# A change to a kernel

A Trainium2 kernel in Tile for eight cores. Each change is traced through the code before it is run; then its result is given, and at the end why.

## The inputs

From the reference program:

~~~python
kernel_name = 'mk_hybrid_d1_jaxref_r8_8b4b0c'
~~~

The reference program's inputs, by name, type and shape, before any split over the cores:

~~~text
L0_attn_a_query: bfloat16 [4, 512, 256]
L0_attn_a_key: bfloat16 [2, 256, 256]
L0_attn_a_value: bfloat16 [2, 256, 256]
L0_attn_a_Wqkv: bfloat16 [768, 256]
L0_attn_a_Wproj: bfloat16 [256, 256]
L0_attn_a_bproj: bfloat16 [256]
L0_attn_b_Wq: bfloat16 [256, 2048]
L0_attn_b_Wk: bfloat16 [256, 2048]
L0_attn_b_Wv: bfloat16 [256, 2048]
L0_attn_b_Wb: bfloat16 [256, 16]
L0_attn_b_bb: bfloat16 [16]
L0_attn_b_Wg: bfloat16 [256, 2048]
L0_attn_b_Wo: bfloat16 [2048, 256]
L0_attn_b_qconv_w: bfloat16 [2048, 4]
L0_attn_b_qconv_b: bfloat16 [2048]
L0_attn_b_kconv_w: bfloat16 [2048, 4]
L0_attn_b_kconv_b: bfloat16 [2048]
L0_attn_b_qn_w: bfloat16 [128]
L0_attn_b_qn_b: bfloat16 [128]
L0_attn_b_kn_w: bfloat16 [128]
L0_attn_b_kn_b: bfloat16 [128]
L0_ffn_w1: bfloat16 [256, 256]
L0_ffn_w3: bfloat16 [256, 256]
L0_ffn_w2: bfloat16 [256, 256]
L0_ffn_wr: bfloat16 [8, 256]
~~~

## The kernel

This version passes the check below. Parts that the changes do not touch are left out, as marked.

~~~python
import numpy as np
import ml_dtypes
from concourse import mybir, bass
from concourse.libnrt import PhysicalAddress, get_dma_mask_from_physical, logical_to_physical_core_id
from concourse.kernels.custom_comms.operand import DstId, remote_transfer
BF = mybir.dt.bfloat16
F32 = mybir.dt.float32
ACT = mybir.ActivationFunctionType
ALU = mybir.AluOpType
AX = mybir.AxisListType
GROUPS = [list(range(8))]
EPS = 1e-5
def input_shard_spec():
    return {
        "L0_attn_b_Wq": (None, "hbm"),
        "L0_attn_b_Wk": (None, "hbm"),
        "L0_attn_b_Wv": (None, "hbm"),
        "L0_attn_b_Wg": (None, "hbm"),
        "L0_attn_b_Wo": ("hbm", None),
        "L0_attn_b_Wb": (None, "hbm"),
        "L0_attn_b_bb": ("hbm",),
        "L0_attn_b_qconv_w": ("hbm", None),
# ... lines 23 to 53 left out
def kernel(tc, ins, outs):
# ... lines 55 to 58 left out
    V, S, G, T = nc.vector, nc.scalar, nc.gpsimd, nc.tensor
    pid = nc.partition_id()
    half = pid % 2
    bq = pid // 2
    def const(arr, name):
        return nc.inline_tensor(np.ascontiguousarray(arr), name=name)
    ident_np = np.eye(128, dtype=np.float32)
    selrow_np = np.zeros((128, 4, 128), np.float32)
    selk_np = np.zeros((128, 4, 128), np.float32)
    msk_np = np.zeros((128, 4), np.float32)
    for h in range(4):
        selrow_np[[h, 4 + h, 8 + h], h, :] = 1.0
        selk_np[h, h, :] = 1.0
        msk_np[4 + h, h] = 1.0
    tri_np = np.triu(np.ones((128, 128), np.float32))
    flag_np = np.zeros((8, 2), np.float32)
    flag_np[0, 0] = 1.0
    flag_np[0:2, 1] = 1.0
# ... lines 77 to 81 left out
    with es:
        cst = es.enter_context(tc.sbuf_pool(name="cst", bufs=1))
        wk = es.enter_context(tc.sbuf_pool(name="wk", bufs=2))
        esa = contextlib.ExitStack()
        pa_ = esa.enter_context(tc.sbuf_pool(name="pa", bufs=1))
        wraw = pa_.tile([96, 2, 256], BF, name="wraw")
        xall = pa_.tile([128, 8, 256], BF, name="xall")
        wqkv_d = ins["L0_attn_a_Wqkv"].rearrange("(j r) d -> j r d", j=4)
        def load_x(b, eng):
            eng.dma_start(out=xall[:, 2 * b:2 * b + 2, :],
                          in_=x[b, bass.ds(half * 256, 256), :].rearrange("(q p) d -> p q d", p=128))
        load_x(0, nc.sync)
        for a in range(2):
            nc.scalar.dma_start(out=wraw[:, a, :], in_=wqkv_d[2 * a:2 * a + 2, bass.ds(bq * 48, 48), :])
        for b in range(1, 4):
            load_x(b, nc.sync)
        ident = cst.tile([128, 128], BF, name="ident")
        G.memset(ident[:], 1.0)
        G.affine_select(out=ident[:], in_=ident[:], pattern=[[1, 128]], compare_op=ALU.is_equal, fill=0.0, base=0, channel_multiplier=-1)
        def load(name, shape, src, dt=BF, eng=None):
            t = cst.tile(shape, dt, name=name)
            (eng or nc.sync).dma_start(out=t[:], in_=src)
            return t
        wsmall = {}
        for nm, key in (("wproj", "L0_attn_a_Wproj"), ("w1", "L0_ffn_w1"), ("w3", "L0_ffn_w3"), ("w2", "L0_ffn_w2")):
            wsmall[nm] = load(nm + "_raw", [128, 2, 256], ins[key].rearrange("(k p) d -> p k d", p=128))
        wr_raw = load("wr_raw", [8, 256], ins["L0_ffn_wr"][:, :])
        cf = load("cf", [128, 260], c_f32[:], F32)
        projm, tri, msk = cf[:, 0:128], cf[:, 128:256], cf[:, 256:260]
        cw = cst.tile([128, 2, 8, 4], BF, name="cw")
        cb = cst.tile([128, 2, 8], BF, name="cb")
        for i, nm in ((1, "k"), (0, "q")):
            nc.sync.dma_start(out=cw[:, i, :, :], in_=ins[f"L0_attn_b_{nm}conv_w"].rearrange("(h p) t -> p h t", p=128))
        nv = cst.tile([128, 4], BF, name="nv")
        for i, nm in enumerate(("qn_w", "qn_b", "kn_w", "kn_b")):
            nc.sync.dma_start(out=nv[:, i:i + 1], in_=ins["L0_attn_b_" + nm][:].unsqueeze(1))
        xown = load("xown", [128, 2, 256], x.rearrange("b s d -> (b s) d")[bass.ds(pid * 256, 256), :].rearrange("(q p) d -> p q d", p=128))
        bproj = load("bproj", [128, 256], ins["L0_attn_a_bproj"][:].unsqueeze(0).broadcast_to([128, 256]))
        flags = load("flags", [128, 2], c_flag[bass.ds(pid, 1), :].broadcast_to([128, 2]), F32)
        bw = {}
        for nm in ("Wg", "Wk", "Wq"):
            bw[nm] = load(nm, [128, 2, 1024], ins["L0_attn_b_" + nm].rearrange("(k p) c -> p k c", p=128))
        for i, nm in ((1, "k"), (0, "q")):
            nc.sync.dma_start(out=cb[:, i, :], in_=ins[f"L0_attn_b_{nm}conv_b"][:].rearrange("(h p) -> p h", p=128),
                              allow_slow_non_contiguous=True)
        wb = load("wb", [128, 2, 8], ins["L0_attn_b_Wb"].rearrange("(k p) h -> p k h", p=128))
        bbr = load("bbr", [128, 8], ins["L0_attn_b_bb"][:].unsqueeze(0).broadcast_to([128, 8]))
        csel = load("csel", [128, 8, 128], c_sel[:])
        selrow, selk = csel[:, 0:4, :], csel[:, 4:8, :]
        bw["Wv"] = load("Wv", [128, 2, 1024], ins["L0_attn_b_Wv"].rearrange("(k p) c -> p k c", p=128))
        wo = load("wo", [128, 8, 256], ins["L0_attn_b_Wo"].rearrange("(h p) o -> p h o", p=128))
        pall1 = cst.tile([128, 8, 16], F32, name="pall1")
        pall2 = cst.tile([128, 8, 16], F32, name="pall2")
        xrows = cst.tile([8, 8, 256], F32, name="xrows")
        xT = cst.tile([128, 2, 2, 256], BF, name="xT")
        recv = cst.tile([128, 2, 512], BF, name="recv")
        kout = cst.tile([128, 8, 512], BF, name="kout")
        kvo = [pa_.tile([128, 2, 392], BF, name=f"kvo{i}") for i in range(2)]
        kvp = [pa_.tile([128, 2, 392], BF, name=f"kvp{i}") for i in range(2)]
        zeros = cst.tile([128, 272], BF, name="zeros")
        V.memset(zeros[:], 0.0)
        neghalf = cst.tile([128, 16], F32, name="neghalf")
        V.memset(neghalf[:], -0.5)
        epst = cst.tile([128, 1], F32, name="epst")
        V.memset(epst[:], EPS)
        onesb = cst.tile([128, 1], BF, name="onesb")
        V.memset(onesb[:], 1.0)
        onesf = cst.tile([128, 128], F32, name="onesf")
        G.memset(onesf[:], 1.0)
        half32 = cst.tile([128, 32], F32, name="half32")
# ... lines 152 to 156 left out
        def layernorm(src, n, dst, pool, tag):
            P = src(0).shape[0]
            st = pool.tile([P, n, 6], F32, name=tag + "_st")
            mv = pool.tile([P, n, 2], F32, name=tag + "_mv")
            rs = pool.tile([P, n, 1], F32, name=tag + "_rs")
            for i in range(n):
                V.bn_stats(out=st[:, i, :], in_=src(i))
                V.bn_aggr(out=mv[:, i, :], in_=st[:, i, :])
            V.tensor_scalar(out=rs[:], in0=mv[:, :, 1:2], scalar1=EPS, scalar2=None, op0=ALU.add)
            G.tensor_tensor(out=rs[:], in0=rs[:], in1=neghalf[:P, 0:n].unsqueeze(2), op=ALU.pow)
            for i in range(n):
                V.tensor_scalar(out=dst(i), in0=src(i), scalar1=mv[:, i, 0:1], scalar2=rs[:, i, :],
                                op0=ALU.subtract, op1=ALU.mult)
        qkt = [pa_.tile([128, 10, 128], BF, name=f"qkt{i}") for i in range(2)]
        for t in qkt:
            G.memset(t[:], 0.0)
        def kv_tile(b, own, n):
            t = (kvo if own else kvp)[b // 2][:, b % 2, :]
            return t[:, 128 * n:128 * n + 128], t[:, 256 + 68 * n:324 + 68 * n].rearrange("p (j e) -> p j e", e=17)
        for b in range(4):
            for n in range(2):
                G.memset(kv_tile(b, True, n)[1][:, :, 16:17], 1.0)
        ctxn = cst.tile([128, 2, 256], BF, name="ctxn")
        ctxT = cst.tile([128, 2, 256], BF, name="ctxT")
        x1 = cst.tile([128, 2, 256], F32, name="x1")
        QM = {}
        wT = {}
        esq = contextlib.ExitStack()
        psa = esq.enter_context(tc.psum_pool(name="psa", bufs=1))
        def tb(shape, dt=F32):
            return psa.tile(list(shape), dt, name="tb", bufs=2)
        esm = contextlib.ExitStack()
        esm.enter_context(tc.manual_schedule(engines={mybir.EngineType.PE, mybir.EngineType.Activation, mybir.EngineType.DVE, mybir.EngineType.Pool}))
        wsum = wk.tile([96, 2, 1], F32, name="wsum")
        V.reduce_sum(out=wsum[:], in_=wraw[:], axis=AX.X)
        V.tensor_scalar(out=wsum[:], in0=wsum[:], scalar1=1.0 / 256, scalar2=None, op0=ALU.mult)
        wcen = pa_.tile([96, 2, 256], BF, name="wcen")
        for a in range(2):
            V.tensor_scalar(out=wcen[:, a, :], in0=wraw[:, a, :], scalar1=wsum[:, a, :], scalar2=None, op0=ALU.subtract)
        pt = tb((128, 2, 192), BF)
        for a in range(2):
            for k in range(2):
                T.transpose(pt[:, k, 96 * a:96 * a + 96], wcen[:, a, 128 * k:128 * k + 128], ident[:96, :96])
        wqkvT = pa_.tile([128, 2, 192], BF, name="wqkvT")
        for c in range(3):
            V.tensor_copy(out=wqkvT[:, :, 64 * c:64 * c + 64].rearrange("p k (j e) -> p k j e", e=16),
                          in_=pt[:].rearrange("p k (j r) -> p k j r", r=48)[:, :, :, 16 * c:16 * c + 16])
        RS, XP = {}, {}
        def prep_x(b):
            pt = tb((128, 2, 2, 128), BF)
            for i in range(2):
                for k in range(2):
                    T.transpose(pt[:, k, i, :], xall[:, 2 * b + i, 128 * k:128 * k + 128], ident[:])
            XP[b] = pt
        def prep_stats(b):
            st = wk.tile([128, 2, 6], F32, name="lna_st")
            mv = wk.tile([128, 2, 2], F32, name="lna_mv")
            rs = wk.tile([128, 2, 1], F32, name="lna_rs")
            for i in range(2):
                V.bn_stats(out=st[:, i, :], in_=xall[:, 2 * b + i, :])
            for i in range(2):
                V.bn_aggr(out=mv[:, i, :], in_=st[:, i, :])
            V.tensor_scalar(out=rs[:], in0=mv[:, :, 1:2], scalar1=EPS, scalar2=None, op0=ALU.add)
            G.tensor_tensor(out=rs[:], in0=rs[:], in1=neghalf[:, 0:2].unsqueeze(2), op=ALU.pow)
            xg = wk.tile([128, 2, 256], BF, name="xg")
            V.tensor_copy(out=xg[:], in_=XP[b][:].rearrange("p k i t -> p k (i t)"))
            RS[b], XP[b] = rs, xg
        def q_blocks(qk, i):
            flat = qk[:].rearrange("p s c -> p (s c)")
            return flat[:, 128 * i:128 * i + 4 * 288].rearrange("p (j f) -> p j f", f=288)[:, :, 0:16]
        def prep_qkv(b):
            xg, qk = XP[b], qkt[b % 2]
            pk = tb((128, 2, 192))
            for i in range(2):
                for k in range(2):
                    T.matmul(pk[:, i, :], xg[:, k, 128 * i:128 * i + 128], wqkvT[:, k, :], start=k == 0, stop=k == 1)
            def src(c):
                return pk[:, :, 64 * c:64 * c + 64].rearrange("p i (j e) -> p i j e", e=16)
            r4 = RS[b][:].unsqueeze(3).broadcast_to([128, 2, 4, 16])
            V.tensor_tensor(out=qk[:, 8:10, :].rearrange("p i (j f) -> p i j f", f=32)[:, :, :, 0:16], in0=src(1), in1=r4, op=ALU.mult)
            for i in range(2):
                V.tensor_tensor(out=q_blocks(qk, i), in0=src(0)[:, i], in1=r4[:, i], op=ALU.mult)
            for i in range(2):
                V.tensor_tensor(out=kv_tile(b, True, i)[1][:, :, 0:16], in0=src(2)[:, i], in1=r4[:, i], op=ALU.mult)
        def prep_t(b):
            qk = qkt[b % 2]
            pt = tb((128, 2, 128), BF)
            for i in range(2):
                T.transpose(pt[:, i, :], qk[:, 8 + i, :], ident[:])
            V.tensor_copy(out=kvo[b // 2][:, b % 2, 0:256], in_=pt[:].rearrange("p i t -> p (i t)"))
            pt = tb((128, 8, 128), BF)
            for i in range(8):
                T.transpose(pt[:, i, :], qk[:, i, :], ident[:])
            QM[b] = pa_.tile([128, 8, 128], BF, name=f"QM{b}")
            V.tensor_copy(out=QM[b][:], in_=pt[:])
        rden = cst.tile([128, 4, 2, 4, 1], F32, name="rden")
        cpb = [psa.tile([128, 2, 2, 4, 17], F32, name=f"cps{i}") for i in range(2)]
        for t in cpb:
            T.matmul(t[:].rearrange("p b q j e -> p (b q j e)"), zeros[:, 0:128], zeros[:], start=True, stop=False, skip_group_check=True)
        CPS = [cpb[b // 2][:, b % 2] for b in range(4)]
        PE = {}
        units = [(b, own, n) for own in (True, False) for b in range(4) for n in range(2)]
        def u_scores(u):
            b, own, n = units[u]
            ps = psa.tile([128, 4, 256], F32, name="sps", bufs=2)
            for jp in range(2):
                T.matmul(ps[:, 2 * jp:2 * jp + 2, :], kv_tile(b, own, n)[0], QM[b][:, 4 * jp:4 * jp + 4, :], start=True, stop=True)
            pe = wk.tile([128, 4, 256], BF, name="pexp", bufs=3)
            S.activation(out=pe[:], in_=ps[:], func=ACT.Exp, scale=0.25)
            PE[u] = pe
        def u_values(u):
            b, own, n = units[u]
            for j in range(4):
                for q in range(2):
                    T.matmul(CPS[b][:, q, j, :], PE[u][:, j, 128 * q:128 * q + 128], kv_tile(b, own, n)[1][:, j, :],
                             start=False, stop=(not own and n == 1), skip_group_check=True)
        def normalise(b, cps):
            V.reciprocal(out=rden[:, b], in_=cps[:, :, :, 16:17])
            V.tensor_tensor(out=ctxn[:, :, 64 * b:64 * b + 64].rearrange("p q (j e) -> p q j e", e=16), in0=cps[:, :, :, 0:16],
                            in1=rden[:, b].broadcast_to([128, 2, 4, 16]), op=ALU.mult)
        def ctx_t(k, alloc):
            pt = alloc((128, 2, 128), BF)
            for q in range(2):
                T.transpose(pt[:, q, :], ctxn[:, q, 128 * k:128 * k + 128], ident[:])
            V.tensor_copy(out=ctxT[:, k, :], in_=pt[:].rearrange("p q t -> p (q t)"))
        def small_weight(nm):
            pt = tb((128, 2, 256), BF)
            for k in range(2):
                for o in range(2):
                    T.transpose(pt[:, k, 128 * o:128 * o + 128], wsmall[nm][:, o, 128 * k:128 * k + 128], ident[:])
            wT[nm] = cst.tile([128, 2, 256], BF, name=nm + "T")
            V.tensor_copy(out=wT[nm][:], in_=pt[:])
        def router_weight():
            pt = tb((128, 2, 8), BF)
            for k in range(2):
                T.transpose(pt[:, k, :], wr_raw[:, 128 * k:128 * k + 128], ident[:8, :8])
            V.tensor_copy(out=wrT[:], in_=pt[:])
        wrT = cst.tile([128, 2, 8], BF, name="wrT")
        cmat = cst.tile([128, 128], BF, name="cmat")
        gm = cst.tile([128, 4, 128], BF, name="gm")
        cbf = cst.tile([128, 2, 8], F32, name="cbf")
        diag = cst.tile([128, 2, 8, 4, 128], BF, name="diag")
        def constants_b():
            cwf = cst.tile([128, 2, 8, 4], F32, name="cwf")
            G.tensor_copy(out=cwf[:], in_=cw[:])
            nvf = cst.tile([128, 4], F32, name="nvf")
            G.tensor_copy(out=nvf[:], in_=nv[:])
            vec = cst.tile([128, 4], F32, name="vec")
            G.tensor_tensor(out=vec[:, 0:1], in0=nvf[:, 0:1], in1=nvf[:, 2:3], op=ALU.mult)
            G.tensor_tensor(out=vec[:, 1:2], in0=nvf[:, 2:3], in1=nvf[:, 1:2], op=ALU.mult)
            G.tensor_tensor(out=vec[:, 2:3], in0=nvf[:, 0:1], in1=nvf[:, 3:4], op=ALU.mult)
            pw = cst.tile([128, 128], F32, name="pw")
            G.tensor_scalar(out=pw[:], in0=projm, scalar1=vec[:, 0:1], scalar2=None, op0=ALU.mult)
            gvb = cst.tile([128, 128], F32, name="gvb")
            G.tensor_copy(out=gvb[:], in_=vec[:, 1:2].broadcast_to([128, 128]))
            bqb = cst.tile([128, 128], F32, name="bqb")
            G.tensor_copy(out=bqb[:], in_=nvf[:, 1:2].broadcast_to([128, 128]))
            pcm = tb((128, 260))
            def m(i):
                if i == 0:
                    T.matmul(pcm[:, 0:128], projm, pw[:], start=True, stop=True)
                elif i == 1:
                    T.matmul(pcm[:, 128:256], gvb[:], projm, start=True, stop=True)
                else:
                    T.matmul(pcm[:, 256:257], projm, vec[:, 2:3], start=True, stop=True)
                    T.matmul(pcm[:, 257:258], bqb[:], nvf[:, 3:4], start=True, stop=True)
            return nvf, cwf, pcm, m
        def constants_c(nvf, pcm):
            cms = cst.tile([128, 258], F32, name="cms")
            V.tensor_copy(out=cms[:], in_=pcm[:, 0:258])
            cadd = cst.tile([128, 2], F32, name="cadd")
            G.tensor_scalar(out=cadd[:], in0=cms[:, 256:258], scalar1=1.0 / 128, scalar2=None, op0=ALU.mult)
            G.tensor_scalar(out=cmat[:], in0=cms[:, 0:128], scalar1=cadd[:, 0:1], scalar2=None, op0=ALU.add)
            for h in range(4):
                G.tensor_scalar(out=gm[:, h, :], in0=cms[:, 128:256], scalar1=cadd[:, 1:2], scalar2=msk[:, h:h + 1],
                                op0=ALU.add, op1=ALU.mult)
            G.tensor_copy(out=cbf[:], in_=cb[:])
        tiles = [(h, i) for h in range(8) for i in (1, 0)]
        def diagonals(c):
            h, i = tiles[c]
            for t in range(4):
                V.tensor_scalar(out=diag[:, i, h, t, :], in0=ident[:], scalar1=cwf[:, i, h, t:t + 1], scalar2=None, op0=ALU.mult)
        xpb = cst.tile([128, 2, 256], F32, name="xpb")
        def send_kv(i, sem):
            p2p(cc, tc, sem,
                lambda r: [(r ^ 1, kvo[i][:].rearrange("p b c -> p (b c)"), kvp[i][:].rearrange("p b c -> p (b c)"), 8)],
                lambda r: None)
        for b in range(2):
            prep_x(b)
            prep_stats(b)
        prep_qkv(0)
        prep_t(0)
        for b in range(4):
            u_scores(2 * b)
            if b < 3:
                prep_qkv(b + 1)
            u_scores(2 * b + 1)
            u_values(2 * b)
            if b < 3:
                prep_t(b + 1)
            if b < 2:
                prep_x(b + 2)
                prep_stats(b + 2)
            if b == 1:
                send_kv(0, s_k0)
            if b == 2:
                send_kv(1, s_k1)
                cc.wait_inc(s_k0, 8, acquire=[kvp[0][:]])
                cc.wait_inc(s_k1, 8, acquire=[kvp[1][:]])
            if b < 3:
                u_values(2 * b + 1)
        for u in range(7, 16):
            if u + 1 < 16:
                u_scores(u + 1)
            if u == 7:
                nvf, cwf, pcm, cmm = constants_b()
            if u == 8:
                small_weight("wproj")
                cmm(0)
            if u == 9:
                small_weight("w1")
                cmm(1)
            if u == 10:
                small_weight("w3")
                cmm(2)
                constants_c(nvf, pcm)
            if u == 11:
                small_weight("w2")
                router_weight()
                V.tensor_tensor(out=xpb[:], in0=xown[:], in1=bproj[:].unsqueeze(1).broadcast_to([128, 2, 256]), op=ALU.add)
            if u == 13:
                ctx_t(0, tb)
            if 10 <= u < 15:
                diagonals(u - 10)
            u_values(u)
            if u >= 9 and u % 2 == 1:
                normalise((u - 8) // 2, CPS[(u - 8) // 2])
        ctx_t(1, tb)
        esq.close()
        esm.close()
        esa.close()
        pb = es.enter_context(tc.sbuf_pool(name="pb", bufs=1, reuse_waits="tile"))
        kx = pb.tile([128, 8, 512], BF, name="ks")
        qx = pb.tile([128, 8, 512], BF, name="qs")
        gx = pb.tile([128, 8, 512], BF, name="gs")
        vx = pb.tile([128, 4, 1024], BF, name="vs")
        ya = [pb.tile([128, 4, 128], BF, name=f"ya{g}") for g in range(2)]
        yb = [pb.tile([128, 4, 128], BF, name=f"yb{g}") for g in range(2)]
        ra = [pb.tile([128, 512], BF, name=f"ra{g}") for g in range(2)]
        rb = [pb.tile([128, 512], BF, name=f"rb{g}") for g in range(2)]
        pre = [pb.tile([128, 516], BF, name=f"pre{i}") for i in range(4)]
# ... lines 408 to 412 left out
        def bank(shape=(128, 512), dt=F32):
            return psb.tile(list(shape), dt, name="bk", bufs=8)
        es.enter_context(tc.manual_schedule(engines={mybir.EngineType.PE, mybir.EngineType.Activation, mybir.EngineType.DVE}))
        dummy = cst.tile([1, 1], F32, name="dummy")
        S.activation(out=dummy[:], in_=rden[0:1, 3, 1, 3, :], func=ACT.Silu)
        for q in range(2):
            po = bank((128, 256))
            for k in range(2):
                T.matmul(po[:], ctxT[:, k, 128 * q:128 * q + 128], wT["wproj"][:, k, :], start=k == 0, stop=k == 1)
            V.tensor_tensor(out=x1[:, q, :], in0=po[:], in1=xpb[:, q, :], op=ALU.add)
        def ln_t(xt, dst, tag):
            xnb = wk.tile([128, 2, 256], BF, name="ffx")
            layernorm(lambda i: xt[:, i, :], 2, lambda i: xnb[:, i, :], wk, tag)
            pt = bank((128, 2, 256), BF)
            for q in range(2):
                for k in range(2):
                    T.transpose(pt[:, k, 128 * q:128 * q + 128], xnb[:, q, 128 * k:128 * k + 128], ident[:])
            V.tensor_copy(out=dst[:], in_=pt[:])
        def ffn(xnT, mid=lambda: None):
            ph = bank((128, 2, 256))
            for o in range(2):
                for k in range(2):
                    T.matmul(ph[:, o, :], wT["w1"][:, k, 128 * o:128 * o + 128], xnT[:, k, :], start=k == 0, stop=k == 1)
            pl = bank((128, 2, 8))
            for q in range(2):
                for k in range(2):
                    T.matmul(pl[:, q, :], xnT[:, k, 128 * q:128 * q + 128], wrT[:, k, :], start=k == 0, stop=k == 1)
            h1 = wk.tile([128, 2, 256], BF, name="h1")
            S.activation(out=h1[:], in_=ph[:], func=ACT.Silu)
            m8 = wk.tile([128, 2, 8], F32, name="m8")
            for q in range(2):
                V.max(out=m8[:, q, :], in_=pl[:, q, :])
            dl = wk.tile([128, 2, 1], F32, name="dl")
            V.tensor_tensor(out=dl[:], in0=m8[:, :, 0:1], in1=m8[:, :, 1:2], op=ALU.subtract)
            th = wk.tile([128, 2, 1], F32, name="th")
            S.activation(out=th[:], in_=dl[:], func=ACT.Tanh, scale=0.5)
            g12 = wk.tile([128, 2, 2], F32, name="g12")
            V.tensor_scalar(out=g12[:, :, 0:1], in0=th[:], scalar1=0.5, scalar2=0.5, op0=ALU.mult, op1=ALU.add)
            V.tensor_scalar(out=g12[:, :, 1:2], in0=th[:], scalar1=-0.5, scalar2=0.5, op0=ALU.mult, op1=ALU.add)
            gk = wk.tile([128, 2, 2, 8], BF, name="gk")
            for q in range(2):
                for k in range(2):
                    V.tensor_scalar(out=gk[:, k, q, :], in0=pl[:, q, :], scalar1=m8[:, q, k:k + 1], scalar2=g12[:, q, k:k + 1],
                                    op0=ALU.is_equal, op1=ALU.mult)
            gt = wk.tile([128, 2, 8], BF, name="gt")
            V.tensor_tensor(out=gt[:], in0=gk[:, 0], in1=gk[:, 1], op=ALU.add)
            h2 = wk.tile([128, 2, 256], BF, name="h2")
            ph2 = bank((128, 2, 256))
            for q in range(2):
                for k in range(2):
                    T.matmul(ph2[:, q, :], h1[:, k, 128 * q:128 * q + 128], wT["w3"][:, k, :], start=k == 0, stop=k == 1)
            S.activation(out=h2[:], in_=ph2[:], func=ACT.Silu)
            mid()
            part = wk.tile([128, 2, 8], F32, name="fpart")
            pp = bank((128, 2, 8))
            for o in range(2):
                for q in range(2):
                    T.matmul(pp[:, o, :], h2[:, q, 128 * o:128 * o + 128], gt[:, q, :], start=q == 0, stop=q == 1)
            V.tensor_copy(out=part[:], in_=pp[:])
            return part
        def ffn_rows(pall):
            tot = wk.tile([128, 16], F32, name="tot")
            V.reduce_sum(out=tot[:], in_=pall[:].rearrange("p r c -> p c r"), axis=AX.X)
            totb = wk.tile([128, 2, 8], BF, name="totb")
            V.tensor_copy(out=totb[:], in_=tot[:].rearrange("p (o e) -> p o e", o=2))
            py = bank((8, 256))
            for k in range(2):
                T.matmul(py[:], totb[:, k, :], wT["w2"][:, k, :], start=k == 0, stop=k == 1)
            return py
        diagonals(5)
        def xmov(k):
            return xT[:, :, k, :]
        def gate(h):
            pg = bank()
            for k in range(2):
                T.matmul(pg[:], bw["Wg"][:, k, 128 * h:128 * h + 128], xmov(k), start=k == 0, stop=k == 1)
            S.activation(out=gx[:, h, :], in_=pg[:], func=ACT.Silu)
        def vproj(n, c):
            pv = bank()
            for k in range(2):
                T.matmul(pv[:], xT[:, n // 2, k, 128 * (n % 2):128 * (n % 2) + 128],
                         bw["Wv"][:, k, 512 * c:512 * c + 512], start=k == 0, stop=k == 1)
            V.tensor_copy(out=vx[:, n, 512 * c:512 * c + 512], in_=pv[:])
# ... lines 496 to 498 left out
        def stage_p(c):
            h, i = tiles[c]
            pp = bank()
            for k in range(2):
                T.matmul(pp[:], bw[wnm[i]][:, k, 128 * h:128 * h + 128], xmov(k), start=k == 0, stop=k == 1)
            V.tensor_copy(out=pre[c % 4][:, 4:516], in_=pp[:])
        xnT1 = cst.tile([128, 2, 256], BF, name="xnT1")
        ln_t(x1, xnT1, "lnf")
        xflat = xnT1[:].rearrange("p k t -> p (k t)")
        p2p(cc, tc, s_xt,
            lambda r: [(r, xflat, xT[:, r % 2, :, :].rearrange("p k t -> p (k t)"), 8),
                       (r ^ 1, xflat, xT[:, r % 2, :, :].rearrange("p k t -> p (k t)"), 8)],
            lambda r: None)
        cc.remote_dma_broadcast_einops(xrows[:], x1[0:8, 0, :], remote_sem=s_xr, repeat="R p f -> S p R f")
        cc.wait_inc(s_xt, 16, acquire=[xT[:]])
# ... lines 514 to 519 left out
        py = ffn_rows(pall1)
        x2r = wk.tile([8, 1, 256], F32, name="x2r")
        V.tensor_tensor(out=x2r[:, 0, :], in0=py[:], in1=xrows[:, 0, :], op=ALU.add)
        xr = wk.tile([8, 1, 256], BF, name="xr")
# ... lines 524 to 528 left out
        pt = bank((128, 2, 8), BF)
        for k in range(2):
            T.transpose(pt[:, k, :], xr[:, 0, 128 * k:128 * k + 128], ident[:8, :8])
        dlt = wk.tile([128, 2, 8], F32, name="dlt")
        V.tensor_tensor(out=dlt[:], in0=pt[:], in1=xT[:, 0, :, 0:8], op=ALU.subtract)
        xfix = wk.tile([128, 2, 8], BF, name="xfix")
# ... lines 535 to 537 left out
        V.tensor_copy(out=xT[:, 0, :, 0:8], in_=xfix[:])
# ... lines 539 to 549 left out
        S.activation(out=gx[:, :, 0:8], in_=pgf[:], func=ACT.Silu)
# ... lines 551 to 554 left out
        stat = psb.tile([128, 4, 8, 2, 2], F32, name="bk", bufs=8)
        def stage_c(c):
            h, i = tiles[c]
            if c + 6 < 16:
                diagonals(c + 6)
            pc = bank()
            for t in range(4):
                T.matmul(pc[:], diag[:, i, h, t, :], pre[c % 4][:, 1 + t:513 + t], start=t == 0, stop=t == 3)
            S.activation(out=dsts[i][:, h, :], in_=pc[:], func=ACT.Silu, bias=cbf[:, i, h:h + 1])
            sq = wk.tile([128, 512], BF, name="sq", bufs=4)
            V.tensor_tensor(out=sq[:], in0=dsts[i][:, h, :], in1=dsts[i][:, h, :], op=ALU.mult)
            sqs[c] = sq
        def stage_s(c):
            h, i = tiles[c]
            for j, t in ((0, dsts[i][:, h, :]), (1, sqs[c][:])):
                for n in range(4):
                    T.matmul(stat[:, n, h, i, j:j + 1], t[:, 128 * n:128 * n + 128], onesb[:], start=True, stop=True)
        mean = pb.tile([128, 4, 8, 2], F32, name="mean")
        var = pb.tile([128, 4, 8, 2], F32, name="var")
        sgm = pb.tile([128, 4, 8, 2], F32, name="sgm")
        lnv = pb.tile([128, 4, 8, 2], F32, name="lnv")
        def variance(g):
            s = slice(4 * g, 4 * g + 4)
            V.tensor_scalar(out=mean[:, :, s], in0=stat[:, :, s, :, 0], scalar1=1.0 / 128, scalar2=None, op0=ALU.mult)
            m2 = wk.tile([128, 4, 4, 2], F32, name="m2")
            V.tensor_tensor(out=m2[:], in0=mean[:, :, s], in1=mean[:, :, s], op=ALU.mult)
            V.scalar_tensor_tensor(out=var[:, :, s], in0=stat[:, :, s, :, 1], scalar=1.0 / 128, in1=m2[:], op0=ALU.mult, op1=ALU.subtract)
            V.tensor_scalar(out=var[:, :, s], in0=var[:, :, s], scalar1=0.0, scalar2=EPS, op0=ALU.max, op1=ALU.add)
        def sigma(g):
            s = slice(4 * g, 4 * g + 4)
            G.tensor_tensor(out=sgm[:, :, s], in0=var[:, :, s], in1=half32[:].rearrange("p (n h i) -> p n h i", n=4, h=4), op=ALU.pow)
        def rows_a(g):
            s = slice(4 * g, 4 * g + 4)
            V.tensor_tensor(out=ya[g][:, :, 0:4], in0=sgm[:, :, s, 1], in1=mean[:, :, s, 1], op=ALU.subtract)
            V.tensor_copy(out=ya[g][:, :, 4:8], in_=sgm[:, :, s, 0])
        def rows_b(g):
            s = slice(4 * g, 4 * g + 4)
            rowt = wk.tile([128, 4, 4], F32, name="rowt")
            V.scalar_tensor_tensor(out=rowt[:], in0=lnv[:, :, s, 0], scalar=-0.5, in1=cum[:, :, s], op0=ALU.mult, op1=ALU.subtract)
            V.tensor_copy(out=yb[g][:, :, 0:4], in_=rowt[:])
            V.scalar_tensor_tensor(out=xcol[:, :, s], in0=lnv[:, :, s, 1], scalar=-0.5, in1=xcol[:, :, s], op0=ALU.mult, op1=ALU.add)
            r1 = wk.tile([128, 4, 4], F32, name="r1")
            V.tensor_tensor(out=r1[:], in0=rowt[:], in1=yb[g][:, :, 0:4], op=ALU.subtract)
            V.tensor_copy(out=yb[g][:, :, 4:8], in_=r1[:])
            V.tensor_tensor(out=yb[g][:, :, 8:12], in0=r1[:], in1=yb[g][:, :, 4:8], op=ALU.subtract)
        def rows_t(y, r):
            pt = bank((128, 512), BF)
            for n in range(4):
                T.transpose(pt[:, 128 * n:128 * n + 128], y[:, n, :], ident[:])
            V.tensor_copy(out=r[:], in_=pt[:])
        def recenter(h):
            pk = bank()
            T.matmul(pk[:], selk[:, h % 4, :], ra[h // 4][:], start=True, stop=True)
            V.tensor_tensor(out=kx[:, h, :], in0=pk[:], in1=kx[:, h, :], op=ALU.add)
        z = pb.tile([128, 4, 8], F32, name="z")
        sp = pb.tile([128, 4, 8], F32, name="sp")
        cum = pb.tile([128, 4, 8], F32, name="cum")
        xcol = pb.tile([128, 4, 8], F32, name="xcol")
        V.tensor_tensor(out=z[:], in0=pz[:], in1=bbr[:].unsqueeze(1).broadcast_to([128, 4, 8]), op=ALU.add)
        S.activation(out=sp[:], in_=z[:], func=ACT.Softplus)
        def cumulate():
            pc = bank((128, 7, 8))
            T.matmul(pc[:, 0:4, :], tri, sp[:], start=True, stop=True)
            T.matmul(pc[:, 4:7, :], onesf[:], sp[:, 0:3, :], start=True, stop=True)
            V.tensor_copy(out=cum[:], in_=pc[:, 0:4, :])
            for m in range(3):
                V.tensor_tensor(out=cum[:, m + 1:4, :], in0=cum[:, m + 1:4, :],
                                in1=pc[:, 4 + m:5 + m, :].broadcast_to([128, 3 - m, 8]), op=ALU.add)
            V.tensor_tensor(out=xcol[:], in0=cum[:], in1=z[:], op=ALU.add)
            V.tensor_tensor(out=xcol[:], in0=xcol[:], in1=sp[:], op=ALU.subtract)
        for c in range(18):
# ... lines 626 to 630 left out
                stage_s(c - 2)
            if c == 3:
                cumulate()
            if c == 4:
                yfl = wk.tile([8, 256], F32, name="yfl")
                V.tensor_scalar(out=yfl[:], in0=py[:], scalar1=flags[0:8, 0:1], scalar2=None, op0=ALU.mult)
                V.tensor_tensor(out=x1[0:8, 0, :], in0=x1[0:8, 0, :], in1=yfl[:], op=ALU.add)
            if c == 9:
# ... lines 639 to 644 left out
            if c == 15:
                S.activation(out=lnv[:, :, 0:4], in_=var[:, :, 0:4], func=ACT.Ln)
                rows_b(0)
            if c >= 14:
                vproj(c - 14, 0)
        variance(1)
        S.activation(out=lnv[:, :, 4:8], in_=var[:, :, 4:8], func=ACT.Ln)
        rows_t(yb[0], rb[0])
        recenter(0)
        vproj(0, 1)
        vproj(1, 1)
        OFF = (0, 512, 1024, 896)
        SEG = ((0, 512), (512, 1024), (1024, 1280))
        dts, qts, mts, ogs = {}, {}, {}, {}
        def decay(h):
            pr = bank()
            T.matmul(pr[:], selrow[:, h % 4, :], rb[h // 4][:], start=True, stop=True)
            dt = wk.tile([128, 1280], BF, name="dt", bufs=3)
            for i in range(4):
                S.activation(out=dt[:, OFF[i]:OFF[i] + 512 - 128 * i], in_=pr[:, 128 * i:512], func=ACT.Exp, bias=xcol[:, i, h:h + 1])
            for base in (0, 896):
                step = 512 if base == 0 else 128
                dv = dt[:, base:base + 2 * step].rearrange("p (b c) -> p b c", b=2)[:, :, 0:128]
                G.affine_select(out=dv, in_=dv, pattern=[[0, 2], [1, 128]], compare_op=ALU.is_ge, fill=0.0, base=0, channel_multiplier=-1)
            dts[h] = dt
        def query(h):
            pq = bank()
            T.matmul(pq[:], cmat[:], qx[:, h, :], start=True, stop=False)
            T.matmul(pq[:], gm[:, h % 4, :], ra[h // 4][:], start=False, stop=True)
            qt = wk.tile([128, 512], BF, name="qt")
            S.copy(out=qt[:], in_=pq[:])
            qts[h] = qt
        def scores(h):
            pas = [bank(), bank(), bank((128, 256))]
            for i in range(4):
                b, o = OFF[i] // 512, OFF[i] % 512
                T.matmul(pas[b][:, o:o + 512 - 128 * i], kx[:, h, 128 * i:128 * i + 128], qts[h][:, 128 * i:512],
                         start=True, stop=True, skip_group_check=True)
            mt = wk.tile([128, 1280], BF, name="mt")
            for b, (lo, hi) in enumerate(SEG):
                V.tensor_tensor(out=mt[:, lo:hi], in0=pas[b][:], in1=dts[h][:, lo:hi], op=ALU.mult)
            mts[h] = mt
        def values(h):
            po = bank()
            for i in range(4):
                T.matmul(po[:, 128 * i:512], vx[:, i, 128 * h:128 * h + 128], mts[h][:, OFF[i]:OFF[i] + 512 - 128 * i],
                         start=i == 0, stop=i == 3, skip_group_check=True)
            og = wk.tile([128, 512], BF, name="og")
            V.tensor_tensor(out=og[:], in0=po[:], in1=gx[:, h, :], op=ALU.mult)
            ogs[h] = og
# ... lines 695 to 700 left out
        pso = [psb.tile([128, 2, 256], F32, name="bk", bufs=8) for i in range(2)]
        def project(h):
            for n in range(4):
                T.matmul(pso[n // 2][:, n % 2, :], ogs[h][:, 128 * n:128 * n + 128], wo[:, h, :],
                         start=h == 0 and n % 2 == 0, stop=h == 7, skip_group_check=True)
# ... lines 706 to 722 left out
        S.activation(out=dummy[:], in_=ogs[7][0:1, 0:1], func=ACT.Silu)
        project(7)
        attb = pb.tile([128, 2, 512], BF, name="attb")
        V.tensor_copy(out=attb[:, 0, :], in_=pso[0][:].rearrange("p q o -> p (q o)"))
        S.copy(out=attb[:, 1, :], in_=pso[1][:].rearrange("p q o -> p (q o)"))
# ... lines 728 to 731 left out
        x3 = cst.tile([128, 2, 256], F32, name="x3")
        V.tensor_tensor(out=x3[:].rearrange("p q o -> p (q o)"), in0=recv[:, 0, :], in1=recv[:, 1, :], op=ALU.add)
        V.tensor_tensor(out=x3[:], in0=x3[:], in1=x1[:], op=ALU.add)
        x3b = cst.tile([128, 512], BF, name="x3b")
        S.copy(out=x3b[:], in_=x3[:].rearrange("p q o -> p (q o)"))
        xnT2 = cst.tile([128, 2, 256], BF, name="xnT2")
# ... lines 738 to 748 left out
        py = ffn_rows(pall2)
        orow = wk.tile([8, 256], BF, name="orow")
        V.tensor_tensor(out=orow[:], in0=py[:], in1=x3[0:8, 0, :], op=ALU.add)
        nc.sync.dma_start(out=out[0, 0:8, :], in_=orow[:])
~~~

## The check

Each version is built for the chip and then run in the instruction-level simulator with its race detector on. The run must end, and the outputs must be finite and agree with the reference within bounds. A version can fail by a data race, a semaphore race, a deadlock, NaN or inf, wrong values, a read of memory that it has not written, or a refusal by the build. The simulator fills memory that was never written with NaN and refuses most reads of bytes that still belong to an earlier tile. Tile gives a tile its slot at its first write; tiles of one tag take their slots in the order in which the code first writes them, while other ready work may be reordered; a deadlock over slots is found when the kernel is built.

## Change 1, to the kernel above

~~~diff
--- before.py
+++ after.py
@@ -90,11 +90,10 @@
         def load_x(b, eng):
             eng.dma_start(out=xall[:, 2 * b:2 * b + 2, :],
                           in_=x[b, bass.ds(half * 256, 256), :].rearrange("(q p) d -> p q d", p=128))
-        load_x(0, nc.sync)
-        for a in range(2):
-            nc.scalar.dma_start(out=wraw[:, a, :], in_=wqkv_d[2 * a:2 * a + 2, bass.ds(bq * 48, 48), :])
-        for b in range(1, 4):
-            load_x(b, nc.sync)
+        for a, eng in ((0, nc.scalar), (1, nc.sync)):
+            eng.dma_start(out=wraw[:, a, :], in_=wqkv_d[2 * a:2 * a + 2, bass.ds(bq * 48, 48), :])
+        for b in range(4):
+            load_x(b, nc.scalar if b % 2 == 0 else nc.sync)
         ident = cst.tile([128, 128], BF, name="ident")
         G.memset(ident[:], 1.0)
         G.affine_select(out=ident[:], in_=ident[:], pattern=[[1, 128]], compare_op=ALU.is_equal, fill=0.0, base=0, channel_multiplier=-1)
@@ -167,9 +166,13 @@
             for i in range(n):
                 V.tensor_scalar(out=dst(i), in0=src(i), scalar1=mv[:, i, 0:1], scalar2=rs[:, i, :],
                                 op0=ALU.subtract, op1=ALU.mult)
-        qkt = [pa_.tile([128, 10, 128], BF, name=f"qkt{i}") for i in range(2)]
+        qkt = [pa_.tile([128, 4, 128], BF, name=f"qkt{i}") for i in range(2)]
         for t in qkt:
             G.memset(t[:], 0.0)
+        hmask = cst.tile([128, 4], F32, name="hmask")
+        G.memset(hmask[:], 0.0)
+        for j in range(4):
+            G.memset(hmask[32 * j:32 * j + 32, j:j + 1], 1.0)
         def kv_tile(b, own, n):
             t = (kvo if own else kvp)[b // 2][:, b % 2, :]
             return t[:, 128 * n:128 * n + 128], t[:, 256 + 68 * n:324 + 68 * n].rearrange("p (j e) -> p j e", e=17)
@@ -187,6 +190,13 @@
             return psa.tile(list(shape), dt, name="tb", bufs=2)
         esm = contextlib.ExitStack()
         esm.enter_context(tc.manual_schedule(engines={mybir.EngineType.PE, mybir.EngineType.Activation, mybir.EngineType.DVE, mybir.EngineType.Pool}))
+        rden = cst.tile([128, 4, 2, 4, 1], F32, name="rden")
+        cpb = [psa.tile([128, 2, 2, 4, 17], F32, name=f"cps{i}") for i in range(2)]
+        def clear(n):
+            for i in range(n):
+                T.matmul(cpb[i % 2][:].rearrange("p b q j e -> p (b q j e)"), zeros[:, 0:128], zeros[:], start=True, stop=False,
+                         skip_group_check=True)
+        clear(22)
         wsum = wk.tile([96, 2, 1], F32, name="wsum")
         V.reduce_sum(out=wsum[:], in_=wraw[:], axis=AX.X)
         V.tensor_scalar(out=wsum[:], in0=wsum[:], scalar1=1.0 / 256, scalar2=None, op0=ALU.mult)
@@ -221,38 +231,32 @@
             xg = wk.tile([128, 2, 256], BF, name="xg")
             V.tensor_copy(out=xg[:], in_=XP[b][:].rearrange("p k i t -> p k (i t)"))
             RS[b], XP[b] = rs, xg
-        def q_blocks(qk, i):
-            flat = qk[:].rearrange("p s c -> p (s c)")
-            return flat[:, 128 * i:128 * i + 4 * 288].rearrange("p (j f) -> p j f", f=288)[:, :, 0:16]
         def prep_qkv(b):
             xg, qk = XP[b], qkt[b % 2]
             pk = tb((128, 2, 192))
             for i in range(2):
                 for k in range(2):
                     T.matmul(pk[:, i, :], xg[:, k, 128 * i:128 * i + 128], wqkvT[:, k, :], start=k == 0, stop=k == 1)
+            r4 = RS[b][:].unsqueeze(3).broadcast_to([128, 2, 4, 16])
             def src(c):
                 return pk[:, :, 64 * c:64 * c + 64].rearrange("p i (j e) -> p i j e", e=16)
-            r4 = RS[b][:].unsqueeze(3).broadcast_to([128, 2, 4, 16])
-            V.tensor_tensor(out=qk[:, 8:10, :].rearrange("p i (j f) -> p i j f", f=32)[:, :, :, 0:16], in0=src(1), in1=r4, op=ALU.mult)
-            for i in range(2):
-                V.tensor_tensor(out=q_blocks(qk, i), in0=src(0)[:, i], in1=r4[:, i], op=ALU.mult)
+            for c in range(2):
+                V.tensor_tensor(out=qk[:, 2 * c:2 * c + 2, :].rearrange("p i (j f) -> p i j f", f=32)[:, :, :, 0:16],
+                                in0=src(c), in1=r4, op=ALU.mult)
             for i in range(2):
                 V.tensor_tensor(out=kv_tile(b, True, i)[1][:, :, 0:16], in0=src(2)[:, i], in1=r4[:, i], op=ALU.mult)
         def prep_t(b):
-            qk = qkt[b % 2]
-            pt = tb((128, 2, 128), BF)
-            for i in range(2):
-                T.transpose(pt[:, i, :], qk[:, 8 + i, :], ident[:])
-            V.tensor_copy(out=kvo[b // 2][:, b % 2, 0:256], in_=pt[:].rearrange("p i t -> p (i t)"))
-            pt = tb((128, 8, 128), BF)
-            for i in range(8):
-                T.transpose(pt[:, i, :], qk[:, i, :], ident[:])
-            QM[b] = pa_.tile([128, 8, 128], BF, name=f"QM{b}")
-            V.tensor_copy(out=QM[b][:], in_=pt[:])
-        rden = cst.tile([128, 4, 2, 4, 1], F32, name="rden")
-        cpb = [psa.tile([128, 2, 2, 4, 17], F32, name=f"cps{i}") for i in range(2)]
-        for t in cpb:
-            T.matmul(t[:].rearrange("p b q j e -> p (b q j e)"), zeros[:, 0:128], zeros[:], start=True, stop=False, skip_group_check=True)
+            pt = tb((128, 4, 128), BF)
+            for i in range(4):
+                T.transpose(pt[:, i, :], qkt[b % 2][:, i, :], ident[:])
+            V.tensor_copy(out=kvo[b // 2][:, b % 2, 0:256], in_=pt[:, 2:4, :].rearrange("p i t -> p (i t)"))
+            QM[b] = pa_.tile([128, 4, 256], BF, name=f"QM{b}")
+            for j in range(4):
+                if j < 2:
+                    V.tensor_scalar(out=QM[b][:, j, :], in0=pt[:, 0:2, :].rearrange("p i t -> p (i t)"), scalar1=hmask[:, j:j + 1],
+                                    scalar2=None, op0=ALU.mult)
+                else:
+                    S.activation(out=QM[b][:, j, :], in_=pt[:, 0:2, :].rearrange("p i t -> p (i t)"), func=ACT.Copy, scale=hmask[:, j:j + 1])
         CPS = [cpb[b // 2][:, b % 2] for b in range(4)]
         PE = {}
         units = [(b, own, n) for own in (True, False) for b in range(4) for n in range(2)]
@@ -260,7 +264,7 @@
             b, own, n = units[u]
             ps = psa.tile([128, 4, 256], F32, name="sps", bufs=2)
             for jp in range(2):
-                T.matmul(ps[:, 2 * jp:2 * jp + 2, :], kv_tile(b, own, n)[0], QM[b][:, 4 * jp:4 * jp + 4, :], start=True, stop=True)
+                T.matmul(ps[:, 2 * jp:2 * jp + 2, :], kv_tile(b, own, n)[0], QM[b][:, 2 * jp:2 * jp + 2, :], start=True, stop=True)
             pe = wk.tile([128, 4, 256], BF, name="pexp", bufs=3)
             S.activation(out=pe[:], in_=ps[:], func=ACT.Exp, scale=0.25)
             PE[u] = pe
@@ -279,26 +283,24 @@
             for q in range(2):
                 T.transpose(pt[:, q, :], ctxn[:, q, 128 * k:128 * k + 128], ident[:])
             V.tensor_copy(out=ctxT[:, k, :], in_=pt[:].rearrange("p q t -> p (q t)"))
-        def small_weight(nm):
-            pt = tb((128, 2, 256), BF)
+        def small_weight(nm, alloc, copy):
+            pt = alloc((128, 2, 256), BF)
             for k in range(2):
                 for o in range(2):
                     T.transpose(pt[:, k, 128 * o:128 * o + 128], wsmall[nm][:, o, 128 * k:128 * k + 128], ident[:])
             wT[nm] = cst.tile([128, 2, 256], BF, name=nm + "T")
-            V.tensor_copy(out=wT[nm][:], in_=pt[:])
-        def router_weight():
-            pt = tb((128, 2, 8), BF)
+            copy(out=wT[nm][:], in_=pt[:])
+        def router_weight(alloc, copy):
+            pt = alloc((128, 2, 8), BF)
             for k in range(2):
                 T.transpose(pt[:, k, :], wr_raw[:, 128 * k:128 * k + 128], ident[:8, :8])
-            V.tensor_copy(out=wrT[:], in_=pt[:])
+            copy(out=wrT[:], in_=pt[:])
         wrT = cst.tile([128, 2, 8], BF, name="wrT")
         cmat = cst.tile([128, 128], BF, name="cmat")
         gm = cst.tile([128, 4, 128], BF, name="gm")
         cbf = cst.tile([128, 2, 8], F32, name="cbf")
         diag = cst.tile([128, 2, 8, 4, 128], BF, name="diag")
-        def constants_b():
-            cwf = cst.tile([128, 2, 8, 4], F32, name="cwf")
-            G.tensor_copy(out=cwf[:], in_=cw[:])
+        def constants_b(alloc):
             nvf = cst.tile([128, 4], F32, name="nvf")
             G.tensor_copy(out=nvf[:], in_=nv[:])
             vec = cst.tile([128, 4], F32, name="vec")
@@ -311,7 +313,7 @@
             G.tensor_copy(out=gvb[:], in_=vec[:, 1:2].broadcast_to([128, 128]))
             bqb = cst.tile([128, 128], F32, name="bqb")
             G.tensor_copy(out=bqb[:], in_=nvf[:, 1:2].broadcast_to([128, 128]))
-            pcm = tb((128, 260))
+            pcm = alloc((128, 260))
             def m(i):
                 if i == 0:
                     T.matmul(pcm[:, 0:128], projm, pw[:], start=True, stop=True)
@@ -320,17 +322,16 @@
                 else:
                     T.matmul(pcm[:, 256:257], projm, vec[:, 2:3], start=True, stop=True)
                     T.matmul(pcm[:, 257:258], bqb[:], nvf[:, 3:4], start=True, stop=True)
-            return nvf, cwf, pcm, m
+            return nvf, pcm, m
         def constants_c(nvf, pcm):
             cms = cst.tile([128, 258], F32, name="cms")
-            V.tensor_copy(out=cms[:], in_=pcm[:, 0:258])
+            S.copy(out=cms[:], in_=pcm[:, 0:258])
             cadd = cst.tile([128, 2], F32, name="cadd")
             G.tensor_scalar(out=cadd[:], in0=cms[:, 256:258], scalar1=1.0 / 128, scalar2=None, op0=ALU.mult)
             G.tensor_scalar(out=cmat[:], in0=cms[:, 0:128], scalar1=cadd[:, 0:1], scalar2=None, op0=ALU.add)
             for h in range(4):
                 G.tensor_scalar(out=gm[:, h, :], in0=cms[:, 128:256], scalar1=cadd[:, 1:2], scalar2=msk[:, h:h + 1],
                                 op0=ALU.add, op1=ALU.mult)
-            G.tensor_copy(out=cbf[:], in_=cb[:])
         tiles = [(h, i) for h in range(8) for i in (1, 0)]
         def diagonals(c):
             h, i = tiles[c]
@@ -344,23 +345,30 @@
         for b in range(2):
             prep_x(b)
             prep_stats(b)
+        clear(4)
         prep_qkv(0)
+        clear(4)
         prep_t(0)
+        prep_qkv(1)
+        clear(4)
         for b in range(4):
             u_scores(2 * b)
             if b < 3:
-                prep_qkv(b + 1)
+                if b < 2:
+                    prep_x(b + 2)
+                prep_t(b + 1)
             u_scores(2 * b + 1)
             u_values(2 * b)
-            if b < 3:
-                prep_t(b + 1)
             if b < 2:
-                prep_x(b + 2)
                 prep_stats(b + 2)
+                prep_qkv(b + 2)
             if b == 1:
                 send_kv(0, s_k0)
             if b == 2:
                 send_kv(1, s_k1)
+                cwf = cst.tile([128, 2, 8, 4], F32, name="cwf")
+                G.tensor_copy(out=cwf[:], in_=cw[:])
+                G.tensor_copy(out=cbf[:], in_=cb[:])
                 cc.wait_inc(s_k0, 8, acquire=[kvp[0][:]])
                 cc.wait_inc(s_k1, 8, acquire=[kvp[1][:]])
             if b < 3:
@@ -368,29 +376,17 @@
         for u in range(7, 16):
             if u + 1 < 16:
                 u_scores(u + 1)
-            if u == 7:
-                nvf, cwf, pcm, cmm = constants_b()
+            u_values(u)
+            if u >= 9 and u % 2 == 1:
+                normalise((u - 8) // 2, CPS[(u - 8) // 2])
             if u == 8:
-                small_weight("wproj")
-                cmm(0)
+                small_weight("wproj", tb, V.tensor_copy)
             if u == 9:
-                small_weight("w1")
-                cmm(1)
-            if u == 10:
-                small_weight("w3")
-                cmm(2)
-                constants_c(nvf, pcm)
-            if u == 11:
-                small_weight("w2")
-                router_weight()
                 V.tensor_tensor(out=xpb[:], in0=xown[:], in1=bproj[:].unsqueeze(1).broadcast_to([128, 2, 256]), op=ALU.add)
             if u == 13:
                 ctx_t(0, tb)
-            if 10 <= u < 15:
-                diagonals(u - 10)
-            u_values(u)
-            if u >= 9 and u % 2 == 1:
-                normalise((u - 8) // 2, CPS[(u - 8) // 2])
+            if 9 <= u < 15:
+                diagonals(u - 9)
         ctx_t(1, tb)
         esq.close()
         esm.close()
@@ -420,6 +416,10 @@
             for k in range(2):
                 T.matmul(po[:], ctxT[:, k, 128 * q:128 * q + 128], wT["wproj"][:, k, :], start=k == 0, stop=k == 1)
             V.tensor_tensor(out=x1[:, q, :], in0=po[:], in1=xpb[:, q, :], op=ALU.add)
+        small_weight("w1", bank, S.copy)
+        small_weight("w3", bank, S.copy)
+        router_weight(bank, S.copy)
+        small_weight("w2", bank, S.copy)
         def ln_t(xt, dst, tag):
             xnb = wk.tile([128, 2, 256], BF, name="ffx")
             layernorm(lambda i: xt[:, i, :], 2, lambda i: xnb[:, i, :], wk, tag)
@@ -479,7 +479,6 @@
             for k in range(2):
                 T.matmul(py[:], totb[:, k, :], wT["w2"][:, k, :], start=k == 0, stop=k == 1)
             return py
-        diagonals(5)
         def xmov(k):
             return xT[:, :, k, :]
         def gate(h):
@@ -631,6 +630,11 @@
                 stage_s(c - 2)
             if c == 3:
                 cumulate()
+                nvf, pcm, cmm = constants_b(bank)
+            if 4 <= c < 7:
+                cmm(c - 4)
+            if c == 7:
+                constants_c(nvf, pcm)
             if c == 4:
                 yfl = wk.tile([8, 256], F32, name="yfl")
                 V.tensor_scalar(out=yfl[:], in0=py[:], scalar1=flags[0:8, 0:1], scalar2=None, op0=ALU.mult)
~~~

### Trace

1. The diff, in order.
- Load hunk: `wraw` halves go on scalar and sync; the four `load_x` alternate scalar/sync.
- `qkt` shrinks from [128,10,128] to [128,4,128]; new `hmask` [128,4] F32 in `cst`, set by Pool memsets.
- `rden` and `cpb` move up; `clear(n)` repeats the zero matmul into `cps0`/`cps1`, called with 22 and then 4 three times.
- `prep_qkv` writes q to slots 0:2 and k to slots 2:4; `prep_t` uses one `tb` tile, and `QM[b]` becomes [128,4,256], masked by DVE (j<2) and ScalarE (j>=2).
- `u_scores` indexes `QM[b][:, 2*jp:2*jp+2, :]`.
- `small_weight`, `router_weight` and `constants_b` take an allocator; `cwf` and `cbf` copies move to b==2; `constants_c` copies on ScalarE.
- The b loop is reordered. The u loop puts values and normalise right after `u_scores(u + 1)`, ahead of the rest, and runs `diagonals(u - 9)`.
- w1, w3, router and w2 transposes move to `bank`; `diagonals(5)` there goes; constants run at c = 3..7.

2. Loads. `((0, nc.scalar), (1, nc.sync))` covers a = 0,1, and `range(4)` covers b = 0..3, so `wraw` and `xall` are fully written. The readers get their waits from Tile. SP and ACT may both issue plain DMAs, so this hunk is complete.

3. Does the new q layout give the same scores? Old `q_blocks` started at 128*i + 288*j = 128*(2j+i) + 32j, so slot 2j+i held head j at columns 32j..32j+15. Flattened, the old `QM` was head j, then 256 queries. Now for c=0 slots 0:2 hold all heads at 32j..32j+15. After the transpose, partition 32j+e holds head j, element e, and `hmask[32*j:32*j+32, j:j+1]` is 1 only there. `QM[:, j, :]` is therefore 256 queries with only head j's rows kept. For jp=1, `QM[b][:, 2:4, :]` is 512 columns, landing in `ps[:, 2:4, :]`, which is one 2 KiB bank. K sits in slots 2:4, and `pt[:, 2:4, :]` goes to `kvo[..., 0:256]`, as before. Columns 16..31 of each group stay zero from the memset. The numbers agree.

4. Is `hmask` fully written, and legally? `G.memset(hmask[:], 0.0)` covers everything, and the ones start at partitions 0, 32, 64 and 96, in SBUF. The readers take it as a [P,1] F32 scalar: `scalar1=hmask[:, j:j+1]` on DVE and `scale=hmask[:, j:j+1]` on ScalarE. The Trainium skill says ACTIVATE's scale may be a per-partition pointer operand, and that copy appears in every table set. It notes special Copy operand handling without its details; bias is left at its default here. A small residual doubt about the builder remains, with no printed line against it.

5. DVE and ScalarE both read `pt` from one bank in `prep_t`. Could that be a collision? The skill's PSUM page counts even read against read on one bank × quadrant as one. Both accesses are to the same tile, though, and Tile serializes same-bank accesses by two engines within a tensor. It costs time only.

6. `clear`. Each matmul is 272 F32 columns (1088 bytes), inside one bank per `cps` tile, with `start=True`: bits cleared, zeros written, bits set. The counts are 22, 4, 4, 4, alternating i % 2. The last `clear(4)` precedes the b loop, whose first `u_values(0)` is the first accumulation. PE is under manual schedule and matmuls complete in program order, so no clear can erase a sum. `zeros` is memset by DVE before. Banks: tb 2, cps 2, sps 2 tiles × 2 banks = 4, total 8.

7. `tb` with two slots, in code order: t1 wqkvT, t2 x0, t3 x1, t4 qkv0, t5 T0, t6 qkv1, t7 x2, t8 T1, t9 qkv2, t10 x3, t11 T2, t12 qkv3, t13 T3.
- t3 needs t1's three DVE copies, issued earlier. t4 needs t2, read by `prep_stats(0)`; t5 needs t3, read by `prep_stats(1)`; t6 needs t4, read in `prep_qkv(0)`.
- First trip: t7 needs t5, whose two ScalarE reads precede exp 0 on Activation. t8 needs t6, read in `prep_qkv(1)`. t9 needs t7, read by `prep_stats(2)`, which precedes `prep_qkv(2)`.
- b=1: t10 needs t8, t11 needs t9, t12 needs t10 through `prep_stats(3)`. b=2: t13 needs t11, all earlier.
- Later ones are wproj and the two `ctx_t`, each read at once.
No wait points forward on an in-order engine.

8. Other rotating tiles. `xg` and `lna_rs` have two buffers: version 2 waits for `prep_qkv(0)`, version 3 for `prep_qkv(1)`, both before the loop. `qkt[0]` is rewritten in `prep_qkv(2)` after `prep_t(0)`, and `qkt[1]` in `prep_qkv(3)` after `prep_t(1)`. `pexp` has three buffers with at most two outstanding: scores 0, 1, values 0, 1; later scores u+1, values u. `sps` frees at each exp.

9. Do the sends carry finished data? `send_kv(0)` at b=1 follows `prep_qkv(0)`, `prep_qkv(1)`, `prep_t(0)`, `prep_t(1)`. `send_kv(1)` at b=2 follows `prep_qkv(3)` at b=1 and `prep_t(3)` at b=2. p2p's body is left out. The waits for 8 keep their place. The new Pool copies before them need only the `cw` and `cb` loads, into fresh `cst` tiles on sync, which wait on no Pool work; and both sends precede the copies, so no core withholds its data behind the other's.

10. u loop. `diagonals(u - 9)` for u = 9..14 gives tiles 0..5, and `stage_c` adds c+6 = 6..15: all 16. `cwf` is bound at b==2. Normalise runs at u=9, 11, 13, 15; `ctx_t(0, tb)` at u=13 reads columns 0:128, batches 0 and 1, finished by u=11. `ctx_t(1, tb)` follows u=15.

11. Moved weights. `wT["wproj"]` is made at u==8, before `po`. w1, w3, `wrT` and w2 are all written before `ln_t` and `ffn` are called; `S.copy` from a bf16 PSUM tile to SBUF is legal. `bank` takes the same shape and dtype arguments.

12. Late constants. `constants_b(bank)` at c==3 binds `nvf, pcm, cmm`; `cmm(0..2)` at c = 4..6 write `pcm` columns 0:258, and `constants_c` at c==7 reads exactly `pcm[:, 0:258]`. `cmat` and `gm` are read in `query`. Its calls are in unprinted lines, after the loop as far as the printed order of `decay`/`query` definitions shows. `cbf` is already written at b==2, before `stage_c`. Can the eight `bk` slots run out? Long holders are `stat`, `pcm`, `py` until c==4 and perhaps `pz`, which is read before the loop; the rest are short. `stat` already outlives more than eight allocations, so slots come from whatever is free. One holder more for c = 4..7 fits.

13. Space. `pa` loses 3072 bytes for the two `qkt`; `cst` gains only `hmask`, with the total not formable from the printed lines. Growth is tiny.

14. Weighing: no certain fault was found. The riskiest new access is ScalarE's masked copy `scale=hmask[:, j:j+1]` out of `pt`, closed by the full memset and by same-tile bank serialization. Next is slot order on `tb`, closed by `prep_stats(b + 2)` standing before `prep_qkv(b + 2)`. The forecast is that it passes, with leftover risk in unprinted lines and builder limits.

Verdict before the run: it passes the check (chance of passing: 85 in 100).

### Result

The version passed the check.

## Why change 1 passed

A near version read memory that it had not written, or went out of bounds:

~~~text
concourse.bass_interp.WorkerFailure: Worker process crashed during simulation: 1 (exit code 1), 2 (exit code 1), 3 (exit code 1), 4 (exit code 1), 5 (exit code 1), 6 (exit code 1), 7 (exit code 1), 8 (exit code 1)
Worker 1 raised RuntimeError: Attempt to read data for sbuf tensor cbf_260 (id: 58) accessed memory that's uninitialized
(The other workers' errors are in this exception's `raised`, and on stderr.)
~~~

From that version to this one:

~~~diff
--- before.py
+++ after.py
@@ -333,5 +333,4 @@
                 G.tensor_scalar(out=gm[:, h, :], in0=cms[:, 128:256], scalar1=cadd[:, 1:2], scalar2=msk[:, h:h + 1],
                                 op0=ALU.add, op1=ALU.mult)
-            G.tensor_copy(out=cbf[:], in_=cb[:])
         tiles = [(h, i) for h in range(8) for i in (1, 0)]
         def diagonals(c):
@@ -370,4 +369,5 @@
                 cwf = cst.tile([128, 2, 8, 4], F32, name="cwf")
                 G.tensor_copy(out=cwf[:], in_=cw[:])
+                G.tensor_copy(out=cbf[:], in_=cb[:])
                 cc.wait_inc(s_k0, 8, acquire=[kvp[0][:]])
                 cc.wait_inc(s_k1, 8, acquire=[kvp[1][:]])
~~~

It could most easily have broken at the `cbf` handover. `stage_c` reads `bias=cbf[:, i, h:h + 1]` for every tile, while this change moves `constants_c` from u == 10 to c == 7 of the `for c in range(18)` loop. In the kernel before, `G.tensor_copy(out=cbf[:], in_=cb[:])` sat inside `constants_c` and so ran long before any `stage_c`.

The near version kept that copy inside the delayed function. The calls of `stage_c` are in left-out lines, but `stage_s(c - 2)` and `if c + 6 < 16` place the first of them before c == 7. Its run stopped with "sbuf tensor cbf_260 ... accessed memory that's uninitialized". Tile orders a read behind writes already issued, so a later copy cannot protect an earlier read.

In the passing version the copy stands at `b == 2`, beside the `cwf` copy and ahead of the whole second stage. Hence every bias read follows its write. What stays in `constants_c`, `cmat` and `gm`, is read in `query`, whose printed definition stands after that loop; its calls are left out.

The rule is the check's own: a version can fail by a read of memory that it has not written. The message confirms it. What a chip would take as bias in the near version was not tried.

The trace in hindsight. The forecast was right. Step 12 decided it: "`cbf` is already written at b==2, before `stage_c`" is the order that the near version lacked, though the trace gave it one short sentence there and ranked a different access as riskiest in step 14. Recounted: banks 2 + 2 + 4 = 8, `cps` 272 × 4 = 1088 bytes, `qkt` 2 × 6 × 128 × 2 = 3072 bytes, diagonals 0..5 then 6..15. The result settles the doubt about `scale=hmask[:, j:j+1]` and the slots of `bk` for build and simulator only. Step 12 leaned on left-out lines for the calls of `query` and for the other `bk` holders; step 9 left p2p's body unread.

To carry over. When a function that prepares several constants is moved later, list each tile it writes and find that tile's first reader; any tile read before the new place, like `cbf` here, needs its write left early.
